# Two gated graph layers, then weighted graph convolution, with residual normalisation

A Trainium2 kernel in raw Bass, and a series of changes to it. Each change is traced through the code, then its result is given.

The kernel makes three passes over 3125 nodes held as 125 partitions by 25 tiles: two gated graph layers, then a weighted graph convolution. In each pass TensorE transposes the node features and multiplies them by the weights, and the vector engine copies the products to `NB`, part of which the sync queue stores as a gather table in DRAM. An edge loop of 800 trips follows, with 125 edges per trip: the gpsimd queue gathers `rows`, the scalar engine computes the sigmoid score in the first two passes, the vector engine builds `onehot` and `msg`, and TensorE accumulates them into PSUM. After the loop the sums go to `AG`, and the vector and scalar engines apply activation and normalisation. All order between engines comes from explicit semaphores, among them one set per pass for the edge loop: `g_idx`, `g_rows`, `g_score`, `g_hot`, `g_oh`, `g_msg` and `g_used`.

## The reference

~~~python
import numpy as np
import jax
import jax.numpy as jnp
def _softmax(x, axis=-1):
    return jax.nn.softmax(x, axis=axis)
def _gelu(x):
    return jax.nn.gelu(x, approximate=True)
def _silu(x):
    return jax.nn.silu(x)
def _sigmoid(x):
    return jax.nn.sigmoid(x)
def _layernorm(x, axis=-1, eps=1e-05):
    m = jnp.mean(x, axis=axis, keepdims=True)
    v = jnp.var(x, axis=axis, keepdims=True)
    return (x - m) / jnp.sqrt(v + eps)
def _scatter_add(tgt, idx, src, axis=0):
    return tgt.at[idx].add(src)
def _segment_sum(src, seg, n):
    return jax.ops.segment_sum(src, seg, n)
kernel_name = 'mk_gnn_resnorm_d2_gnn_r32_1cd0ec'
def setup_inputs(seed: int=0):
    np.random.seed(seed)
    _w = jnp.asarray
    def _rec_inputs():
        import jax
        import jax.numpy as jnp
        _gk = jax.random.key(seed)
        x = -0.0003713 + 1 * jax.random.normal(jax.random.fold_in(_gk, 1), (3125, 128), jnp.float32)
        src = jax.random.randint(jax.random.fold_in(_gk, 2), (100000,), 0, 3125, jnp.int32)
        dst = jax.random.randint(jax.random.fold_in(_gk, 3), (100000,), 0, 3125, jnp.int32)
        _o = jnp.argsort(dst, stable=True)
        src = src[_o]
        dst = dst[_o]
        edge_weight = jax.random.uniform(jax.random.fold_in(_gk, 13), (100000,), jnp.float32, 0.0, 1)
        return (x, src, dst, edge_weight)
    x, src, dst, edge_weight = _rec_inputs()
    def _L0_gnn_setup():
        import jax, jax.numpy as jnp
        import numpy as np
        N_NODES = 3125
        N_EDGES = 20000
        D = 128
        L = 2
        def _layer_norm(h, g, b, eps=1e-05):
            mu = jnp.mean(h, axis=-1, keepdims=True)
            var = jnp.mean((h - mu) ** 2, axis=-1, keepdims=True)
            return (h - mu) * jax.lax.rsqrt(var + eps) * g + b
        key = jax.random.key(seed)
        ks = jax.random.split(key, 8)
        s = 1.0 / np.sqrt(D)
        return {'x': jax.random.normal(ks[0], (N_NODES, D), jnp.float32), 'edge_index': jax.random.randint(ks[1], (2, N_EDGES), 0, N_NODES, jnp.int32), 'Ws': jax.random.normal(ks[2], (L, D, D), jnp.float32) * s, 'bs': jax.random.normal(ks[3], (L, D), jnp.float32) * s, 'Wn': jax.random.normal(ks[4], (L, D, D), jnp.float32) * s, 'bn': jax.random.normal(ks[5], (L, D), jnp.float32) * s, 'Wa': jax.random.normal(ks[6], (L, 2 * D), jnp.float32) * s, 'ba': jax.random.normal(ks[7], (L,), jnp.float32) * s, 'gamma': jnp.ones((L, D), jnp.float32), 'beta': jnp.zeros((L, D), jnp.float32)}
    _L0_gnn_all = _L0_gnn_setup()
    _L0_gnn_in = {k: v for k, v in _L0_gnn_all.items() if k in ('Ws', 'bs', 'Wn', 'bn', 'Wa', 'ba', 'gamma', 'beta')}
    del _L0_gnn_all
    def _L1_gnn_setup():
        import jax, jax.numpy as jnp
        import numpy as np
        N = 3125
        E = 100000
        F_IN = 128
        C = 128
        key = jax.random.key(seed)
        k1, k2, k3, k4, k5, k6 = jax.random.split(key, 6)
        features = jax.random.normal(k1, (N, F_IN), dtype=jnp.float32)
        kernel = jax.random.normal(k2, (F_IN, C), dtype=jnp.float32) * (1.0 / np.sqrt(F_IN))
        bias = jax.random.normal(k3, (C,), dtype=jnp.float32) * 0.01
        edge_vals = jax.random.uniform(k4, (E,), dtype=jnp.float32)
        edge_row = jnp.sort(jax.random.randint(k5, (E,), 0, N, dtype=jnp.int32))
        edge_col = jax.random.randint(k6, (E,), 0, N, dtype=jnp.int32)
        return {'features': features, 'kernel': kernel, 'bias': bias, 'edge_vals': edge_vals, 'edge_row': edge_row, 'edge_col': edge_col}
    _L1_gnn_all = _L1_gnn_setup()
    _L1_gnn_in = {k: v for k, v in _L1_gnn_all.items() if k in ('kernel', 'bias')}
    del _L1_gnn_all
    return {'x': x, 'src': src, 'dst': dst, 'edge_weight': edge_weight, 'L0_gnn_Ws': _L0_gnn_in['Ws'], 'L0_gnn_bs': _L0_gnn_in['bs'], 'L0_gnn_Wn': _L0_gnn_in['Wn'], 'L0_gnn_bn': _L0_gnn_in['bn'], 'L0_gnn_Wa': _L0_gnn_in['Wa'], 'L0_gnn_ba': _L0_gnn_in['ba'], 'L0_gnn_gamma': _L0_gnn_in['gamma'], 'L0_gnn_beta': _L0_gnn_in['beta'], 'L1_gnn_kernel': _L1_gnn_in['kernel'], 'L1_gnn_bias': _L1_gnn_in['bias']}
def reference(x, src, dst, edge_weight, L0_gnn_Ws, L0_gnn_bs, L0_gnn_Wn, L0_gnn_bn, L0_gnn_Wa, L0_gnn_ba, L0_gnn_gamma, L0_gnn_beta, L1_gnn_kernel, L1_gnn_bias):
    import jax
    import jax.numpy as jnp
    def _L0_gnn_ref(x, edge_index, Ws, bs, Wn, bn, Wa, ba, gamma, beta):
        import jax, jax.numpy as jnp
        import numpy as np
        N_NODES = 3125
        N_EDGES = 20000
        D = 128
        L = 2
        def _layer_norm(h, g, b, eps=1e-05):
            mu = jnp.mean(h, axis=-1, keepdims=True)
            var = jnp.mean((h - mu) ** 2, axis=-1, keepdims=True)
            return (h - mu) * jax.lax.rsqrt(var + eps) * g + b
        num_nodes = x.shape[0]
        row, col = (edge_index[0], edge_index[1])
        for l in range(L):
            out_self = x @ Ws[l] + bs[l]
            neigh = x[row] @ Wn[l] + bn[l]
            logits = x[col] @ Wa[l, :D] + neigh @ Wa[l, D:] + ba[l]
            score = jax.nn.sigmoid(logits)[:, None]
            agg = jax.ops.segment_sum(neigh * score, col, num_segments=num_nodes)
            ssum = jax.ops.segment_sum(score, col, num_segments=num_nodes)
            h = jax.nn.gelu(out_self + agg / (ssum + 1e-06), approximate=False) + x
            x = _layer_norm(h, gamma[l], beta[l])
        return x
    def _L1_gnn_ref(features, kernel, bias, edge_vals, edge_row, edge_col):
        import jax, jax.numpy as jnp
        import numpy as np
        N = 3125
        E = 100000
        F_IN = 128
        C = 128
        h = features @ kernel
        msgs = edge_vals[:, None] * h[edge_col]
        out = jax.ops.segment_sum(msgs, edge_row, num_segments=features.shape[0])
        return jax.nn.relu(out + bias)
    edge_index = jnp.stack([src, dst])
    x = _layernorm(x + _L0_gnn_ref(x, edge_index, L0_gnn_Ws, L0_gnn_bs, L0_gnn_Wn, L0_gnn_bn, L0_gnn_Wa, L0_gnn_ba, L0_gnn_gamma, L0_gnn_beta), axis=-1)
    x = _layernorm(x + _L1_gnn_ref(x, L1_gnn_kernel, L1_gnn_bias, edge_weight, src, dst), axis=-1)
    return x
_drawn_inputs = setup_inputs
def setup_inputs(seed=0):
    import zlib
    import numpy as np
    out = dict(_drawn_inputs(seed))
    spreads = {'L0_gnn_gamma': (1.0, 0.2), 'L0_gnn_beta': (0.0, 0.1)}
    factors = {'L0_gnn_ba': 8.0, 'L1_gnn_bias': 8.0}
    for name, (base, spread) in spreads.items():
        noise = np.random.default_rng([zlib.crc32(name.encode()), seed]).standard_normal(out[name].shape)
        drawn = base * np.exp(spread * noise) if base else spread * noise
        out[name] = jnp.asarray(drawn.astype(out[name].dtype))
    for name, factor in factors.items():
        out[name] = (out[name] * factor).astype(out[name].dtype)
    return out
~~~

## The kernel

This version passes the check below.

~~~python
from contextlib import ExitStack
import concourse.bass as bass
from concourse import mybir
ALU = mybir.AluOpType
ACT = mybir.ActivationFunctionType
AX = mybir.AxisListType
F32 = mybir.dt.float32
I32 = mybir.dt.int32
EPS_NORM = 1e-5
EPS_SCORE = 1e-6
ROUND = float(3 << 22)
def gnn_kernel(nc, x, src, dst, edge_weight, Ws, bs, Wn, bn, Wa, ba, gamma, beta, kernel1, bias1, out):
    N, D = x.shape
    E = src.shape[0]
    L = Ws.shape[0]
    P = 125
    T = N // P
    K = E // P
    assert N == P * T and E == P * K and D == 128
    W = 2 * D + 2
    NEIGH, B, SELF, A = 0, D, D + 1, 2 * D + 1
    PER_BANK = 4
    GROUPS = -(-T // PER_BANK)
    PASSES = L + 1
    with ExitStack() as ctx:
        def sb(name, shape, dt=F32):
            return ctx.enter_context(nc.sbuf_tensor(name, shape, dt))
        def sem(name):
            return ctx.enter_context(nc.semaphore(name))
        ps = ctx.enter_context(nc.psum_tensor("ps", [128, 8, 512], F32))
        x0 = sb("x0", [P, T, D])
        xs = sb("xs", [P, T, D])
        xT = sb("xT", [D, T, P])
        NB = sb("NB", [P, T, W])
        AG = sb("AG", [P, T, D + 1])
        wide = sb("wide", [D, L, W])
        kern = sb("kern", [D, D])
        biasw = sb("biasw", [P, L, W])
        wa2 = sb("wa2", [D, L, D])
        prod = sb("prod", [D, D])
        gam = sb("gam", [P, L, D])
        bet = sb("bet", [P, L, D])
        bi1 = sb("bi1", [P, D])
        src_i = sb("src_i", [P, K], I32)
        dst_i = sb("dst_i", [P, K], I32)
        wgt = sb("wgt", [P, K])
        src_hl = sb("src_hl", [P, 2, K])
        dst_hl = sb("dst_hl", [P, 2, K])
        tmp = sb("tmp", [P, T, D])
        st = sb("st", [P, 4, T])
        a_col = sb("a_col", [P, T])
        iota_i = sb("iota_i", [P, D], I32)
        iota = sb("iota", [P, D])
        part_i = sb("part_i", [P, 1], I32)
        part = sb("part", [P, 1])
        ident = sb("ident", [P, P])
        gidx = sb("gidx", [P, 1], I32)
        aidx = sb("aidx", [P, 1], I32)
        rows = sb("rows", [P, D + 1])
        a_dst = sb("a_dst", [P, 1])
        score = sb("score", [P, 1])
        oh_hi = sb("oh_hi", [P, P])
        oh_lo = sb("oh_lo", [P, T])
        oh_s = sb("oh_s", [P, T])
        onehot = sb("onehot", [P, T, P])
        pool_idx = sb("pool_idx", [P, 1], I32)
        msg = sb("msg", [P, D])
        table = nc.dram_tensor("node_table", [N, D + 1], F32).ap()
        a_table = nc.dram_tensor("a_table", [N, 1], F32).ap()
        s_x = sem("s_x")
        s_w = sem("s_w")
        s_e = sem("s_e")
        s_iota = sem("s_iota")
        s_ident = sem("s_ident")
        s_wide = sem("s_wide")
        s_edges = sem("s_edges")
        s_v = sem("s_v")
        s_xt = sem("s_xt")
        s_xtc = sem("s_xtc")
        s_nb = sem("s_nb")
        s_nbc = sem("s_nbc")
        s_acol = sem("s_acol")
        s_tab = sem("s_tab")
        g_idx = [sem(f"g_idx{l}") for l in range(PASSES)]
        g_rows = [sem(f"g_rows{l}") for l in range(PASSES)]
        g_score = [sem(f"g_score{l}") for l in range(PASSES)]
        g_oh = [sem(f"g_oh{l}") for l in range(PASSES)]
        g_msg = [sem(f"g_msg{l}") for l in range(PASSES)]
        g_used = [sem(f"g_used{l}") for l in range(PASSES)]
        g_hot = [sem(f"g_hot{l}") for l in range(PASSES)]
        g_pad = [sem(f"g_pad{l}") for l in range(PASSES)]
        s_pre = sem("s_pre")
        s_gelu = sem("s_gelu")
        s_cen = sem("s_cen")
        s_sq = sem("s_sq")
        s_var = sem("s_var")
        s_std = sem("s_std")
        s_new = sem("s_new")
        s_out = sem("s_out")
        NDMA_W = 0
        block = ctx.enter_context(nc.Block())
        x_dram = x.rearrange("(p t) d -> p t d", t=T)
        out_dram = out.rearrange("(p t) d -> p t d", t=T)
        @block.sync
        def _(sp):
            sp.dma_start(x0[:], x_dram).then_inc(s_x, 16)
            sp.dma_start(xs[:], x_dram).then_inc(s_x, 16)
            for l in range(L):
                sp.dma_start(wide[:, l, NEIGH:NEIGH + D], Wn[l]).then_inc(s_w, 16)
                sp.dma_start(wide[:, l, SELF:SELF + D], Ws[l]).then_inc(s_w, 16)
                sp.dma_start(wide[:, l, A:A + 1], Wa[l, 0:D].unsqueeze(1)).then_inc(s_w, 16)
                sp.dma_start(wa2[:, l, :], Wa[l, D:2 * D].partition_broadcast(D)).then_inc(s_w, 16)
                sp.dma_start(biasw[:, l, NEIGH:NEIGH + D], bn[l].partition_broadcast(P)).then_inc(s_w, 16)
                sp.dma_start(biasw[:, l, SELF:SELF + D], bs[l].partition_broadcast(P)).then_inc(s_w, 16)
                sp.dma_start(biasw[:, l, A:A + 1], ba[l:l + 1].partition_broadcast(P)).then_inc(s_w, 16)
                sp.dma_start(gam[:, l, :], gamma[l].partition_broadcast(P)).then_inc(s_w, 16)
                sp.dma_start(bet[:, l, :], beta[l].partition_broadcast(P)).then_inc(s_w, 16)
            sp.dma_start(kern[:], kernel1).then_inc(s_w, 16)
            sp.dma_start(bi1[:], bias1.partition_broadcast(P)).then_inc(s_w, 16)
            sp.dma_start(src_i[:], src.rearrange("(p k) -> p k", k=K)).then_inc(s_e, 16)
            sp.dma_start(dst_i[:], dst.rearrange("(p k) -> p k", k=K)).then_inc(s_e, 16)
            sp.dma_start(wgt[:], edge_weight.rearrange("(p k) -> p k", k=K)).then_inc(s_e, 16)
            for l in range(PASSES):
                sp.wait_ge(s_nbc, T * (l + 1))
                sp.dma_start(table.rearrange("(p t) d -> p t d", t=T), NB[:, :, 0:D + 1]).then_inc(s_tab, 16)
                if l < L:
                    sp.wait_ge(s_acol, l + 1)
                    sp.dma_start(a_table.rearrange("(p t) d -> p (t d)", t=T), a_col[:]).then_inc(s_tab, 16)
            sp.wait_ge(s_new, PASSES + 1)
            sp.dma_start(out_dram, xs[:]).then_inc(s_out, 16)
            sp.wait_ge(s_out, 16)
            sp.wait_ge(s_tab, 16 * (2 * L + 1))
        W_LOADED = 16 * (9 * L + 2)
        @block.gpsimd
        def _(pool):
            nc.gpsimd.iota(iota_i[:], pattern=[[1, D]], base=0, channel_multiplier=0).then_inc(s_iota, 1)
            nc.gpsimd.iota(part_i[:], pattern=[[0, 1]], base=0, channel_multiplier=1).then_inc(s_iota, 1)
            for l in range(PASSES):
                pool.wait_ge(s_tab, 16 * min(2 * (l + 1), 2 * L + 1))
                per = 32 if l < L else 16
                with pool.Fori(0, K) as k:
                    pool.wait_ge(g_idx[l], 2 * k + 2)
                    pool.wait_ge(g_msg[l], k + 1)
                    pool.sem_inc(g_pad[l],1)
                    pool.indirect_dma_start(rows[:], None, table, bass.IndirectOffsetOnAxis(gidx[:], 0)).then_inc(g_rows[l], 16)
                    if l < L:
                        pool.indirect_dma_start(a_dst[:], None, a_table, bass.IndirectOffsetOnAxis(aidx[:], 0)).then_inc(g_rows[l], 16)
        @block.tensor
        def _(pe):
            pe.wait_ge(s_ident, 1)
            for l in range(PASSES):
                if l == 0:
                    pe.wait_ge(s_x, 32)
                else:
                    pe.wait_ge(s_new, l)
                for g in range(GROUPS):
                    tiles = range(g * PER_BANK, min(T, (g + 1) * PER_BANK))
                    for t in tiles:
                        last = pe.transpose(ps[:, g, (t % PER_BANK) * P:(t % PER_BANK + 1) * P], xs[:, t, :], ident[:])
                    last.then_inc(s_xt, 1)
                pe.wait_ge(s_w, W_LOADED)
                pe.wait_ge(s_wide, 2 * L)
                for t in range(T):
                    pe.wait_ge(s_xtc, l * GROUPS + max(t // PER_BANK, min(t, GROUPS - 1)) + 1)
                    if t >= 8:
                        pe.wait_ge(s_nbc, l * T + t - 7)
                    if l < L:
                        pe.matmul(ps[0:P, t % 8, 0:W], xT[:, t, :], wide[:, l, :], start=True, stop=True).then_inc(s_nb, 1)
                    else:
                        pe.matmul(ps[0:P, t % 8, 0:D], xT[:, t, :], kern[:], start=True, stop=True).then_inc(s_nb, 1)
                def chunk(k, first):
                    pe.wait_ge(g_oh[l], k + 1)
                    pe.wait_ge(g_msg[l], k + 2)
                    for t in range(T):
                        last = pe.matmul(ps[0:P, t // PER_BANK, (t % PER_BANK) * D:(t % PER_BANK + 1) * D], onehot[:, t, :], msg[:],
                                         start=(first and t % PER_BANK == 0), stop=False, skip_group_check=True)
                    if l < L:
                        last = pe.matmul(ps[0:P, 7, 0:T], oh_hi[:], oh_s[:], start=first, stop=False, skip_group_check=True)
                    last.then_inc(g_used[l], 1)
                pe.sem_inc(g_used[l], 1)
                pe.wait_ge(s_nbc, (l + 1) * T)
                chunk(0, True)
                with pe.Fori(1, K) as k:
                    chunk(k, False)
        @block.scalar
        def _(act):
            for l in range(PASSES):
                for g in range(1, GROUPS, 2):
                    n = min(T, (g + 1) * PER_BANK) - g * PER_BANK
                    act.wait_ge(s_xt, l * GROUPS + g + 1)
                    act.wait_ge(s_xtc, l * GROUPS + g)
                    nc.scalar.copy(xT[:, g * PER_BANK:g * PER_BANK + n, :], ps[:, g, 0:n * P].rearrange("q (t p) -> q t p", p=P)).then_inc(s_xtc, 1)
                if l < L:
                    with act.Fori(0, K) as k:
                        act.wait_ge(g_rows[l], 32 * k + 32)
                        nc.scalar.activation(score[:], rows[:, D:D + 1], ACT.Sigmoid, bias=a_dst[:]).then_inc(g_score[l], 1)
                    act.wait_ge(s_pre, l + 1)
                    nc.scalar.activation(tmp[:], tmp[:], ACT.Gelu).then_inc(s_gelu, 1)
                for n in range(2 if l == L - 1 else 1):
                    i = l + n + (1 if l == L else 0)
                    act.wait_ge(s_cen, i + 1)
                    nc.scalar.activation(AG[:, :, 0:D], xs[:], ACT.Square).then_inc(s_sq, 1)
                    act.wait_ge(s_var, i + 1)
                    nc.scalar.activation(st[:, 2, :], st[:, 1, :], ACT.Sqrt).then_inc(s_std, 1)
        @block.vector
        def _(dve):
            steps = [0]
            def link(ins):
                ins.then_inc(s_v, 1)
                steps[0] += 1
                dve.wait_ge(s_v, steps[0])
            def spread(v):
                return v.unsqueeze(2).to_broadcast([P, T, D])
            def along(v):
                return v.unsqueeze(1).to_broadcast([P, T, D])
            dve.wait_ge(s_iota, 2)
            link(nc.vector.tensor_copy(iota[:], iota_i[:]))
            link(nc.vector.tensor_copy(part[:], part_i[:]))
            nc.vector.tensor_scalar(ident[:], iota[:, 0:P], part[:], None, ALU.is_equal).then_inc(s_ident, 1)
            dve.wait_ge(s_w, W_LOADED)
            for l in range(L):
                link(nc.vector.tensor_tensor_reduce(prod[:], wide[:, l, NEIGH:NEIGH + D], wa2[:, l, :], 1.0, 0.0, ALU.mult, ALU.add, wide[:, l, B:B + 1]))
                link(nc.vector.tensor_tensor_reduce(prod[0:P], biasw[:, l, NEIGH:NEIGH + D], wa2[0:P, l, :], 1.0, 0.0, ALU.mult, ALU.add, biasw[:, l, B:B + 1]))
                dve.sem_inc(s_wide, 2)
            dve.wait_ge(s_e, 48)
            for ids, hl in ((src_i, src_hl), (dst_i, dst_hl)):
                link(nc.vector.tensor_copy(hl[:, 1, :], ids[:]))
                link(nc.vector.tensor_scalar(hl[:, 0, :], hl[:, 1, :], -(T - 1) / 2, 1.0 / T, ALU.add, ALU.mult))
                link(nc.vector.tensor_scalar(hl[:, 0, :], hl[:, 0, :], ROUND, None, ALU.add))
                link(nc.vector.tensor_scalar(hl[:, 0, :], hl[:, 0, :], -ROUND, None, ALU.add))
                link(nc.vector.scalar_tensor_tensor(hl[:, 1, :], hl[:, 0, :], -float(T), hl[:, 1, :], ALU.mult, ALU.add))
            for l in range(PASSES):
                for g in range(0, GROUPS, 2):
                    n = min(T, (g + 1) * PER_BANK) - g * PER_BANK
                    dve.wait_ge(s_xt, l * GROUPS + g + 1)
                    if g:
                        dve.wait_ge(s_xtc, l * GROUPS + g)
                    nc.vector.tensor_copy(xT[:, g * PER_BANK:g * PER_BANK + n, :], ps[:, g, 0:n * P].rearrange("q (t p) -> q t p", p=P)).then_inc(s_xtc, 1)
                for t in range(T):
                    dve.wait_ge(s_nb, l * T + t + 1)
                    if l < L:
                        nc.vector.tensor_tensor(NB[:, t, :], ps[0:P, t % 8, 0:W], biasw[:, l, :], ALU.add).then_inc(s_nbc, 1)
                    else:
                        nc.vector.tensor_copy(NB[:, t, 0:D], ps[0:P, t % 8, 0:D]).then_inc(s_nbc, 1)
                dve.wait_ge(s_nbc, T * (l + 1))
                if l < L:
                    nc.vector.tensor_copy(a_col[:], NB[:, :, A]).then_inc(s_acol, 1)
                g_i, o_hl = (src_i, dst_hl) if l < L else (dst_i, src_hl)
                dve.sem_inc(g_msg[l], 1)
                with dve.Fori(0, K) as k:
                    nc.vector.tensor_copy(gidx[:], g_i[:, bass.ds(k, 1)]).then_inc(g_idx[l], 1)
                    nc.vector.tensor_copy(aidx[:], dst_i[:, bass.ds(k, 1)]).then_inc(g_idx[l], 1)
                    dve.wait_ge(g_used[l], k + 1)
                    nc.vector.tensor_scalar(oh_hi[:], iota[:, 0:P], o_hl[:, 0, bass.ds(k, 1)], None, ALU.is_equal).then_inc(g_hot[l], 1)
                    nc.vector.tensor_scalar(oh_lo[:], iota[:, 0:T], o_hl[:, 1, bass.ds(k, 1)], None, ALU.is_equal).then_inc(g_hot[l], 1)
                    dve.wait_ge(g_hot[l], 2 * k + 2)
                    nc.vector.tensor_tensor(onehot[:], oh_hi[:].unsqueeze(1).to_broadcast([P, T, P]), oh_lo[:].unsqueeze(2).to_broadcast([P, T, P]), ALU.mult).then_inc(g_oh[l], 1)
                    if l < L:
                        dve.wait_ge(g_score[l], k + 1)
                        nc.vector.tensor_scalar(oh_s[:], oh_lo[:], score[:], None, ALU.mult)
                        nc.vector.tensor_scalar(msg[:], rows[:, 0:D], score[:], None, ALU.mult).then_inc(g_msg[l], 1)
                    else:
                        dve.wait_ge(g_rows[l], 16 * k + 16)
                        nc.vector.tensor_scalar(msg[:], rows[:, 0:D], wgt[:, bass.ds(k, 1)], None, ALU.mult).then_inc(g_msg[l], 1)
                dve.wait_ge(g_used[l], K + 1)
                for g in range(GROUPS):
                    n = min(T, (g + 1) * PER_BANK) - g * PER_BANK
                    link(nc.vector.tensor_copy(AG[:, g * PER_BANK:g * PER_BANK + n, 0:D], ps[0:P, g, 0:n * D].rearrange("p (t d) -> p t d", d=D)))
                if l < L:
                    link(nc.vector.tensor_scalar(st[:, 0, :], ps[0:P, 7, 0:T], EPS_SCORE, None, ALU.add))
                    link(nc.vector.reciprocal(st[:, 0, :], st[:, 0, :]))
                    link(nc.vector.tensor_tensor(tmp[:], AG[:, :, 0:D], spread(st[:, 0, :]), ALU.mult))
                    link(nc.vector.tensor_tensor(tmp[:], tmp[:], NB[:, :, SELF:SELF + D], ALU.add))
                    dve.sem_inc(s_pre, 1)
                    dve.wait_ge(s_gelu, l + 1)
                    link(nc.vector.tensor_tensor(xs[:], xs[:], tmp[:], ALU.add))
                else:
                    link(nc.vector.tensor_tensor(tmp[:], AG[:, :, 0:D], along(bi1[:]), ALU.add))
                    link(nc.vector.tensor_scalar(tmp[:], tmp[:], 0.0, None, ALU.max))
                    link(nc.vector.tensor_tensor(xs[:], xs[:], tmp[:], ALU.add))
                for n in range(2 if l == L - 1 else 1):
                    i = l + n + (1 if l == L else 0)
                    affine = l < L and n == 0
                    if n:
                        link(nc.vector.tensor_tensor(xs[:], xs[:], x0[:], ALU.add))
                    link(nc.vector.tensor_reduce(st[:, 0, :], xs[:], AX.X, ALU.add))
                    link(nc.vector.tensor_scalar(st[:, 0, :], st[:, 0, :], -1.0 / D, None, ALU.mult))
                    nc.vector.tensor_tensor(xs[:], xs[:], spread(st[:, 0, :]), ALU.add).then_inc(s_cen, 1)
                    dve.wait_ge(s_sq, i + 1)
                    link(nc.vector.tensor_reduce(st[:, 1, :], AG[:, :, 0:D], AX.X, ALU.add))
                    nc.vector.tensor_scalar(st[:, 1, :], st[:, 1, :], 1.0 / D, EPS_NORM, ALU.mult, ALU.add).then_inc(s_var, 1)
                    dve.wait_ge(s_std, i + 1)
                    link(nc.vector.reciprocal(st[:, 0, :], st[:, 2, :]))
                    ins = nc.vector.tensor_tensor(xs[:], xs[:], spread(st[:, 0, :]), ALU.mult)
                    if affine:
                        link(ins)
                        link(nc.vector.tensor_tensor(xs[:], xs[:], along(gam[:, l, :]), ALU.mult))
                        ins = nc.vector.tensor_tensor(xs[:], xs[:], along(bet[:, l, :]), ALU.add)
                    if l == L - 1 and n == 0:
                        link(ins)
                    else:
                        ins.then_inc(s_new, 2 if l == L else 1)
                        dve.wait_ge(s_new, PASSES + 1 if l == L else l + 1)
_INS = ['x', 'src', 'dst', 'edge_weight', 'L0_gnn_Ws', 'L0_gnn_bs', 'L0_gnn_Wn', 'L0_gnn_bn', 'L0_gnn_Wa', 'L0_gnn_ba',
        'L0_gnn_gamma', 'L0_gnn_beta', 'L1_gnn_kernel', 'L1_gnn_bias']
def kernel(**inputs):
    import numpy as _np
    import concourse.bacc as _bacc
    from concourse import mybir as _mybir
    from concourse.bass_utils import run_bass_kernel_spmd as _run
    nc = _bacc.Bacc("TRN2", target_bir_lowering=False, num_devices=1)
    arrays, args = {}, []
    for name in _INS:
        a = _np.ascontiguousarray(inputs[name])
        arrays[f"in_{name}_dram"] = a
        args.append(nc.dram_tensor(f"in_{name}_dram", a.shape, _mybir.dt.from_np(a.dtype), kind="ExternalInput").ap())
    out = nc.dram_tensor("out_dram", (3125, 128), _mybir.dt.float32, kind="ExternalOutput").ap()
    gnn_kernel(nc, *args, out)
    r = _run(nc, [arrays], core_ids=[0])
    return r.results[0]["out_dram"]
~~~

## The check

Each version is built for the chip and then run in the instruction-level simulator with its race detector on. The run must end, and the outputs must be finite and agree with the reference within bounds. A version can fail by a data race (a PSUM bank conflict among them), a semaphore race, a deadlock, NaN or inf, wrong values, a read of memory that it has not written, or a refusal by the build. The simulator fills memory that was never written with NaN and refuses most reads of bytes that still belong to an earlier tile.

## Change 1, to the kernel above

~~~diff
--- before.py
+++ after.py
@@ -140,7 +140,7 @@
                 per = 32 if l < L else 16
                 with pool.Fori(0, K) as k:
                     pool.wait_ge(g_idx[l], 2 * k + 2)
-                    pool.wait_ge(g_msg[l], k + 1)
+                    pool.wait_ge(g_msg[l], k)
                     pool.sem_inc(g_pad[l],1)
                     pool.indirect_dma_start(rows[:], None, table, bass.IndirectOffsetOnAxis(gidx[:], 0)).then_inc(g_rows[l], 16)
                     if l < L:
@@ -170,14 +170,13 @@
                         pe.matmul(ps[0:P, t % 8, 0:D], xT[:, t, :], kern[:], start=True, stop=True).then_inc(s_nb, 1)
                 def chunk(k, first):
                     pe.wait_ge(g_oh[l], k + 1)
-                    pe.wait_ge(g_msg[l], k + 2)
+                    pe.wait_ge(g_msg[l], k + 1)
                     for t in range(T):
                         last = pe.matmul(ps[0:P, t // PER_BANK, (t % PER_BANK) * D:(t % PER_BANK + 1) * D], onehot[:, t, :], msg[:],
                                          start=(first and t % PER_BANK == 0), stop=False, skip_group_check=True)
                     if l < L:
                         last = pe.matmul(ps[0:P, 7, 0:T], oh_hi[:], oh_s[:], start=first, stop=False, skip_group_check=True)
                     last.then_inc(g_used[l], 1)
-                pe.sem_inc(g_used[l], 1)
                 pe.wait_ge(s_nbc, (l + 1) * T)
                 chunk(0, True)
                 with pe.Fori(1, K) as k:
@@ -246,11 +245,10 @@
                 if l < L:
                     nc.vector.tensor_copy(a_col[:], NB[:, :, A]).then_inc(s_acol, 1)
                 g_i, o_hl = (src_i, dst_hl) if l < L else (dst_i, src_hl)
-                dve.sem_inc(g_msg[l], 1)
                 with dve.Fori(0, K) as k:
                     nc.vector.tensor_copy(gidx[:], g_i[:, bass.ds(k, 1)]).then_inc(g_idx[l], 1)
                     nc.vector.tensor_copy(aidx[:], dst_i[:, bass.ds(k, 1)]).then_inc(g_idx[l], 1)
-                    dve.wait_ge(g_used[l], k + 1)
+                    dve.wait_ge(g_used[l], k)
                     nc.vector.tensor_scalar(oh_hi[:], iota[:, 0:P], o_hl[:, 0, bass.ds(k, 1)], None, ALU.is_equal).then_inc(g_hot[l], 1)
                     nc.vector.tensor_scalar(oh_lo[:], iota[:, 0:T], o_hl[:, 1, bass.ds(k, 1)], None, ALU.is_equal).then_inc(g_hot[l], 1)
                     dve.wait_ge(g_hot[l], 2 * k + 2)
@@ -262,7 +260,7 @@
                     else:
                         dve.wait_ge(g_rows[l], 16 * k + 16)
                         nc.vector.tensor_scalar(msg[:], rows[:, 0:D], wgt[:, bass.ds(k, 1)], None, ALU.mult).then_inc(g_msg[l], 1)
-                dve.wait_ge(g_used[l], K + 1)
+                dve.wait_ge(g_used[l], K)
                 for g in range(GROUPS):
                     n = min(T, (g + 1) * PER_BANK) - g * PER_BANK
                     link(nc.vector.tensor_copy(AG[:, g * PER_BANK:g * PER_BANK + n, 0:D], ps[0:P, g, 0:n * D].rearrange("p (t d) -> p t d", d=D)))
~~~

The change removes the increments that raise g_msg[l] and g_used[l] by one before the edge loop and lowers every wait on those two semaphores by one. Two things are to be checked: whether each lowered wait still stands for the same finished work on rows, msg and onehot, and whether the first iteration on every engine can proceed with both semaphores at zero.

The gather fills `rows`, and the vector engine's `msg` multiplication reads it and raises `g_msg[l]` by one per trip. Counting from 0, `pool.wait_ge(g_msg[l], k)` is met once trips 0 to k-1 have written `msg`, so gather k replaces rows already used. `chunk` waits for `k + 1`, which the multiplication of trip k supplies.

`dve.wait_ge(g_used[l], k)` needs k finished chunks. Each chunk's increment hangs on its last matmul, and the Trainium skill's page "TensorE: Matmul & The Clock Gate" says matmuls complete in program order, so `onehot` and `msg` of trip k-1 have been read. The closing wait for `K` takes 800 increments from 800 chunks. Every lowered wait names the same work.

At k = 0 the gather and the vector queue both wait for 0 and go on. The gather raises `g_rows[l]`, `msg` follows and makes `g_msg[l]` 1, then `chunk(0, True)` runs and makes `g_used[l]` 1. No step needs a later increment.

Verdict: it passes the check.

Result: the version passed the check.

## Change 2, to the kernel above

~~~diff
--- before.py
+++ after.py
@@ -271,7 +271,7 @@
                     link(nc.vector.reciprocal(st[:, 0, :], st[:, 0, :]))
                     link(nc.vector.tensor_tensor(tmp[:], AG[:, :, 0:D], spread(st[:, 0, :]), ALU.mult))
                     link(nc.vector.tensor_tensor(tmp[:], tmp[:], NB[:, :, SELF:SELF + D], ALU.add))
-                    dve.sem_inc(s_pre, 1)
+                    nc.vector.tensor_copy(st[0:1, 3, 0:1], st[0:1, 0, 0:1]).then_inc(s_pre, 1)
                     dve.wait_ge(s_gelu, l + 1)
                     link(nc.vector.tensor_tensor(xs[:], xs[:], tmp[:], ALU.add))
                 else:
~~~

The change replaces the vector queue's bare increment of s_pre with a one-element tensor_copy from st row 0 into st row 3 that raises s_pre when it completes. Two things are to be checked: whether s_pre rises only after the last write of tmp that the Gelu reads, and whether the copy reads a written element of st and writes one that no other instruction uses.

`tmp` is written twice before the increment: by the multiplication with the reciprocal and by the addition of the `SELF` columns of `NB`. Both stand inside `link`, which raises `s_v` and has the vector queue wait for that count. The copy therefore issues when `tmp` is complete, and its completion adds 1 to `s_pre`. The branch runs for l = 0 and l = 1, giving 1 and 2, and the scalar queue waits for `l + 1` before its Gelu.

The source `st[0:1, 0, 0:1]` lies in row 0, which the linked `reciprocal` filled on all 125 partitions and 25 columns. The destination lies in row 3, while every other line uses rows 0, 1 or 2 of `st`.

Row 0 is next overwritten by the normalisation's `tensor_reduce`, and pass 1 writes row 3 again. Both stand behind `dve.wait_ge(s_gelu, l + 1)`. The Gelu that raises `s_gelu` waited for the copy's own increment, so the copy's read and write are finished by then.

Verdict: it passes the check.

Result: the version passed the check.

## Change 3, on top of change 1

~~~diff
--- before.py
+++ after.py
@@ -177,6 +177,7 @@
                     if l < L:
                         last = pe.matmul(ps[0:P, 7, 0:T], oh_hi[:], oh_s[:], start=first, stop=False, skip_group_check=True)
                     last.then_inc(g_used[l], 1)
+                pe.sem_inc(g_used[l], 1)
                 pe.wait_ge(s_nbc, (l + 1) * T)
                 chunk(0, True)
                 with pe.Fori(1, K) as k:
~~~

The change has the tensor queue raise g_used[l] by one before chunk(0, True), while the vector queue's waits on g_used[l] keep their present counts. Two things are to be checked: whether oh_hi, onehot, oh_s and msg are overwritten only after the previous chunk's matmuls have read them, and whether the copies from ps into AG begin only after the last chunk has finished.

The vector queue writes `oh_hi` each trip after `dve.wait_ge(g_used[l], k)`. In trip 0 two instructions read `oh_hi`: the `onehot` product on the vector engine and the last matmul of `chunk(0, True)`. In the version it starts from, a count of 1 means that chunk 0 is done. Chunk 0 waited for `g_oh[l]`, so the product was done too.

Now `pe.sem_inc(g_used[l], 1)` supplies that 1 before chunk 0 starts. In trip 1 the vector queue issues its two index copies and then overwrites `oh_hi`. The waits it has passed cover less: `g_hot[l]` at 2 covers the writes of `oh_hi` and `oh_lo`, and `g_score[l]` leads back through the gather to the copies of trip 0. None covers the product's read of `oh_hi`, so the write races with it. On a chip the chunk's last matmul, 25 matmuls into chunk 0, could read the replaced one-hot.

After the loop, `K` = 800 is met by the extra increment and 799 chunks, so the copies into `AG` race with chunk 799. That second fault lies 799 trips later.

Verdict: it fails with a data race.

Result: the version failed with a data race.

~~~text
RaceCondition: Single-core race (core 0)
WRITE(oh_hi) without proper synchronization with prior op READ(oh_hi) which is DVE instruction #56, but this WRITE is only synchronized with DVE instructions through #55.
Prior Instruction I-849 : DVE TensorTensor wait:S[g_hot0]>=R[DVE_tmp_846] out=[dt.float32@onehot_set:[[3125, 125], [1, 3125]]] in=[dt.float32@oh_hi_set:[[125, 125], [0, 25], [1, 125]], dt.float32@oh_lo_set:[[25, 125], [1, 25], [0, 125]]] op=AluOpType.mult  update:S[g_oh0]++1
[cut]
~~~

## Change 4, to the kernel above

~~~diff
--- before.py
+++ after.py
@@ -246,7 +246,6 @@
                 if l < L:
                     nc.vector.tensor_copy(a_col[:], NB[:, :, A]).then_inc(s_acol, 1)
                 g_i, o_hl = (src_i, dst_hl) if l < L else (dst_i, src_hl)
-                dve.sem_inc(g_msg[l], 1)
                 with dve.Fori(0, K) as k:
                     nc.vector.tensor_copy(gidx[:], g_i[:, bass.ds(k, 1)]).then_inc(g_idx[l], 1)
                     nc.vector.tensor_copy(aidx[:], dst_i[:, bass.ds(k, 1)]).then_inc(g_idx[l], 1)
~~~

The change removes the vector queue's increment of g_msg[l] before the edge loop and leaves every wait on g_msg[l] at its present count. Two things are to be checked: whether chunk's wait for k + 2 can be met for the last k, and whether the first gather's wait on g_msg[l] can be met by an increment that does not itself depend on that gather.

Only the `msg` multiplication now raises `g_msg[l]`, once per trip, so a pass gives at most 800. For the last k, 799, `pe.wait_ge(g_msg[l], k + 2)` asks for 801, which cannot be reached. That alone would stop the loop, but the queues stop in the first trip.

At k = 0 the vector queue writes `gidx` and `aidx`, so `g_idx[l]` reaches 2. Its wait for `g_used[l]` at 1 is met by TensorE's increment before the chunk. It builds `oh_hi`, `oh_lo` and `onehot`, then waits for `g_score[0]` at 1. The scalar queue raises that only after `g_rows[0]` reaches 32, which takes both gathers of trip 0. The gpsimd queue holds those gathers behind `pool.wait_ge(g_msg[l], k + 1)`, a count of 1, while `g_msg[0]` is 0.

The increment to 1 belongs to the `msg` multiplication, which stands behind the wait for `g_score[0]`. The circle runs from `g_msg` to `g_score` to `g_rows` and back to `g_msg`. TensorE waits for `g_msg[0]` at 2 in `chunk(0, True)`, and no queue can move.

Verdict: it deadlocks.

Result: the version deadlocked.

~~~text
DeadlockException: Deadlock detected!
simulate(): machine quiescent with 43 timeline(s) still parked — deadlock:
  core 0 I-109: parked on SemWait { wait: SyncWait { sync_type: semaphore, id: 126, ant_name: Some("g_msg0"), wait_mode: sem_ge_reg, wait_value: None, wait_reg: Some("Pool_tmp_106") }, receive_overhead_ns: 8 }
  core 0 I-263: parked on DeviceAcquire { device: Engine { engine: PE, component: WAIT_STAGE }, role: OTHER, parts: DeviceParts { mask: 65535, mode: 0 } }
  core 0 I-263: parked on SemWait { wait: SyncWait { sync_type: semaphore, id: 126, ant_name: Some("g_msg0"), wait_mode: sem_ge_imm, wait_value: Some(2), wait_reg: None }, receive_overhead_ns: 29 }
  core 0 I-264: parked on DeviceAcquire { device: Engine { engine: PE, component: WAIT_STAGE }, role: OTHER, parts: DeviceParts { mask: 65535, mode: 0 } }
[cut]
~~~

## Change 5, to the kernel above

~~~diff
--- before.py
+++ after.py
@@ -140,8 +140,8 @@
                 per = 32 if l < L else 16
                 with pool.Fori(0, K) as k:
                     pool.wait_ge(g_idx[l], 2 * k + 2)
-                    pool.wait_ge(g_msg[l], k + 1)
-                    pool.sem_inc(g_pad[l],1)
+                    pool.wait_ge(g_msg[l], k)
+                    pool.engine_nop()
                     pool.indirect_dma_start(rows[:], None, table, bass.IndirectOffsetOnAxis(gidx[:], 0)).then_inc(g_rows[l], 16)
                     if l < L:
                         pool.indirect_dma_start(a_dst[:], None, a_table, bass.IndirectOffsetOnAxis(aidx[:], 0)).then_inc(g_rows[l], 16)
~~~

The change lowers the gpsimd queue's wait on g_msg[l] from k + 1 to k, keeps the increment before the loop, and puts an engine_nop where g_pad[l] was incremented. Two things are to be checked: whether the waits left before each gather still order it after the last read of rows, and whether anything depends on g_pad[l] or the instruction that raised it.

The vector queue raises `g_msg[l]` once before the loop and once per `msg` multiplication, so a wait for k covers trips 0 to k-2 only. The multiplication of trip k-1, which also reads `rows`, is left to `pool.wait_ge(g_idx[l], 2 * k + 2)`. Two copies raise `g_idx[l]` per trip, so that count needs both copies of trip k, and they stand behind the `msg` multiplication of trip k-1 on the vector queue. The Trainium skill's PSUM page calls this queue strict FIFO, so when the second copy completes, the multiplication has read `rows`.

The scalar engine's reads of `rows` and `a_dst` are older still, since in those passes `msg` waits for `g_score[l]` at `k + 1`. Each gather therefore follows every reader of its target. At k = 0 the wait is for 0, and `chunk` still waits for `k + 2`, which includes the initial increment.

`g_pad` appears in its creation and in the removed line only, and no queue waits on it. The `engine_nop` touches no buffer, and both waits still stand before the gathers.

Verdict: it passes the check.

Result: the version passed the check.

## Change 6, on top of change 1

~~~diff
--- before.py
+++ after.py
@@ -141,7 +141,7 @@
                 with pool.Fori(0, K) as k:
                     pool.wait_ge(g_idx[l], 2 * k + 2)
                     pool.wait_ge(g_msg[l], k)
-                    pool.sem_inc(g_pad[l],1)
+                    pool.engine_nop()
                     pool.indirect_dma_start(rows[:], None, table, bass.IndirectOffsetOnAxis(gidx[:], 0)).then_inc(g_rows[l], 16)
                     if l < L:
                         pool.indirect_dma_start(a_dst[:], None, a_table, bass.IndirectOffsetOnAxis(aidx[:], 0)).then_inc(g_rows[l], 16)
@@ -269,7 +269,7 @@
                     link(nc.vector.reciprocal(st[:, 0, :], st[:, 0, :]))
                     link(nc.vector.tensor_tensor(tmp[:], AG[:, :, 0:D], spread(st[:, 0, :]), ALU.mult))
                     link(nc.vector.tensor_tensor(tmp[:], tmp[:], NB[:, :, SELF:SELF + D], ALU.add))
-                    dve.sem_inc(s_pre, 1)
+                    nc.vector.tensor_copy(st[0:1, 3, 0:1], st[0:1, 0, 0:1]).then_inc(s_pre, 1)
                     dve.wait_ge(s_gelu, l + 1)
                     link(nc.vector.tensor_tensor(xs[:], xs[:], tmp[:], ALU.add))
                 else:
~~~

The change puts an engine_nop where the gpsimd queue incremented g_pad[l], and raises s_pre from a one-element tensor_copy within st instead of a bare increment. Two things are to be checked: whether each gather still follows its waits on g_idx[l] and g_msg[l] with no reader of g_pad[l], and whether that copy raises s_pre only after tmp is complete without disturbing live values in st.

No increment of `g_msg[l]` precedes the edge loop here, so `g_msg[l]` counts finished `msg` multiplications. `pool.wait_ge(g_msg[l], k)` means that trips 0 to k-1 have consumed `rows`, and `g_idx[l]` at `2 * k + 2` means that both index copies of trip k are written. Both waits stand before the gathers on the gpsimd queue. `g_pad` was created and incremented but never waited on, and the `engine_nop` in its place reads and writes no buffer. Each gather keeps its order.

The two writes of `tmp` are linked through `s_v`, so the vector queue reaches the new copy only when `tmp` is complete. The copy adds 1 to `s_pre` in each of passes 0 and 1, matching the scalar queue's `l + 1`.

It reads one element of row 0 of `st`, just filled by the linked `reciprocal`, and writes row 3, which no other line names. Row 0 is rewritten by `tensor_reduce` after `dve.wait_ge(s_gelu, l + 1)`. The Gelu behind that count waited for `s_pre`, so the copy is already complete.

Verdict: it passes the check.

Result: the version passed the check.
